# A change to a kernel

A Trainium2 kernel in raw Bass. Each change is traced through the code before it is run; then its result is given, and at the end why.

## The inputs

From the reference program:

~~~python
kernel_name = 'mk_adj_preln_d1_adj_r2_2ffb13'
_drawn_inputs = setup_inputs
def setup_inputs(seed: int=0):
    np.random.seed(seed)
    _w = jnp.asarray
    def _rec_inputs():
        import jax
        import jax.numpy as jnp
        _gk = jax.random.key(seed)
        x = -0.0001538 + 1 * jax.random.normal(jax.random.fold_in(_gk, 1), (64, 128, 384), jnp.float32)
        _a = jax.random.bernoulli(jax.random.fold_in(_gk, 2), 0.125, (64, 128, 128))
        _af = _a.astype(jnp.float32)
        _af = _af * jax.random.uniform(jax.random.fold_in(_gk, 3), (64, 128, 128), jnp.float32, 0.05, 0.999992)
        adj = _af
        return (x, adj)
    x, adj = _rec_inputs()
    def _L0_gnn_setup():
        import jax, jax.numpy as jnp
        import numpy as np
        B, N, D, H = (8, 512, 384, 12)
        HD = D // H
        def _split_heads(x):
            b, n, _ = x.shape
            return x.reshape(b, n, H, HD).transpose(0, 2, 1, 3)
        key = jax.random.key(seed)
        ks = jax.random.split(key, 10)
        input_graph = jax.random.normal(ks[0], (B, N, D), dtype=jnp.float32)
        u = jax.random.uniform(ks[1], (B, N, N), dtype=jnp.float32)
        keep = jax.random.uniform(ks[2], (B, N, N)) < 0.15
        adj = jnp.where(keep, u, 0.0)
        s = 1.0 / np.sqrt(D)
        Wq = jax.random.normal(ks[3], (D, D), dtype=jnp.float32) * s
        bq = jnp.zeros((D,), dtype=jnp.float32)
        Wk = jax.random.normal(ks[4], (D, D), dtype=jnp.float32) * s
        bk = jnp.zeros((D,), dtype=jnp.float32)
        Wv = jax.random.normal(ks[5], (D, D), dtype=jnp.float32) * s
        bv = jnp.zeros((D,), dtype=jnp.float32)
        beta = jnp.asarray(0.1, dtype=jnp.float32)
        return {'input_graph': input_graph, 'adj': adj, 'Wq': Wq, 'bq': bq, 'Wk': Wk, 'bk': bk, 'Wv': Wv, 'bv': bv, 'beta': beta}
    _L0_gnn_all = _L0_gnn_setup()
    _L0_gnn_in = {k: v for k, v in _L0_gnn_all.items() if k in ('Wq', 'bq', 'Wk', 'bk', 'Wv', 'bv', 'beta')}
    del _L0_gnn_all
    return {'x': x, 'adj': adj, 'L0_gnn_Wq': _L0_gnn_in['Wq'], 'L0_gnn_bq': _L0_gnn_in['bq'], 'L0_gnn_Wk': _L0_gnn_in['Wk'], 'L0_gnn_bk': _L0_gnn_in['bk'], 'L0_gnn_Wv': _L0_gnn_in['Wv'], 'L0_gnn_bv': _L0_gnn_in['bv'], 'L0_gnn_beta': _L0_gnn_in['beta']}
def setup_inputs(seed=0):
    import zlib
    import numpy as np
    out = dict(_drawn_inputs(seed))
    spreads = {'L0_gnn_bq': (0.0, 0.8), 'L0_gnn_bk': (0.0, 0.8), 'L0_gnn_bv': (0.0, 0.1)}
    factors = {}
    for name, (base, spread) in spreads.items():
        noise = np.random.default_rng([zlib.crc32(name.encode()), seed]).standard_normal(out[name].shape)
        drawn = base * np.exp(spread * noise) if base else spread * noise
        out[name] = jnp.asarray(drawn.astype(out[name].dtype))
    for name, factor in factors.items():
        out[name] = (out[name] * factor).astype(out[name].dtype)
    return out
~~~

## The kernel

This version passes the check below.

~~~python
from contextlib import ExitStack
import concourse.bass as bass
from concourse import mybir
F32 = mybir.dt.float32
F32R = mybir.dt.float32r
ALU = mybir.AluOpType
ACT = mybir.ActivationFunctionType
AX = mybir.AxisListType
HEADS = 12
GROUP = 4
EPS = 1e-5
MASKED = -9.0e15
RING = 4
QK_UNITS = 6
STRETCH_1 = [[(0, 0, 5)], [(1, 4, 9)], [(3, 0, 5)], [(4, 5, 9)]]
STRETCH_2 = [[(0, 5, 9), (1, 0, 4)], [(2, 0, 9)], [(3, 5, 9), (4, 0, 5)], [(5, 0, 9)]]
STORE_1 = [[], [1], [2], [4]]
STORE_2 = [[0], [], [3], [5]]
def gnn_attention(nc, x, adj, wq, bq, wk, bk, wv, bv, beta, out):
    B, N, D = x.shape
    HD = D // HEADS
    P = 128
    KC = D // P
    HC = P // HD
    NG = B // GROUP
    SCALE = float(HD) ** -0.5
    assert N == P and D % P == 0 and P % HD == 0 and KC == 3 and HC == 4 and NG == 16
    FIRST_LOOP, LAST_LOOP = 2, NG - 3
    x_v = x.rearrange("(g s) t d -> t g s d", s=GROUP)
    adj_v = adj.rearrange("(g s) q k -> q g s k", s=GROUP)
    with ExitStack() as ctx:
        def sb(name, shape, dt=F32):
            return ctx.enter_context(nc.sbuf_tensor(name, shape, dt))
        def pb(name, shape):
            return ctx.enter_context(nc.psum_tensor(name, shape, F32))
        def sem(name):
            return ctx.enter_context(nc.semaphore(name))
        w_raw = sb("w_raw", [P, KC, 3 * D])
        w_hi = sb("w_hi", [P, KC, 3 * D], F32R)
        w_lo = sb("w_lo", [P, KC, 3 * D], F32R)
        ident = sb("ident", [P, P])
        bq_raw = sb("bq_raw", [P, KC])
        bq_scaled = sb("bq_scaled", [P, KC])
        bk_col = sb("bk_col", [P, KC])
        bv_rows = sb("bv_rows", [P, D])
        beta_col = sb("beta_col", [P, 1])
        minus_half = sb("minus_half", [P, 1])
        eps_col = sb("eps_col", [P, 1])
        x_ring = sb("x_ring", [P, RING * GROUP * D])
        bn6 = sb("bn6", [P, GROUP, 6])
        meanvar = sb("meanvar", [P, GROUP, 2])
        var_eps = sb("var_eps", [P, GROUP])
        rstd = sb("rstd", [P, GROUP])
        xhat = sb("xhat", [P, GROUP, D])
        h_hi = [sb(f"h_hi{i}", [P, KC, GROUP * N], F32R) for i in range(2)]
        h_lo = [sb(f"h_lo{i}", [P, KC, GROUP * N], F32R) for i in range(2)]
        qk = [sb(f"qk{i}", [P, QK_UNITS, GROUP * N]) for i in range(2)]
        adj_in = [sb(f"adj_in{i}", [P, GROUP, N]) for i in range(2)]
        mask_term = sb("mask_term", [P, N])
        bias = [sb(f"bias{i}", [P, GROUP, N]) for i in range(2)]
        probs = sb("probs", [P, 2, HC, KC, N])
        v = sb("v", [P, 2, D])
        negmax = sb("negmax", [P, 2, HEADS])
        rowsum = sb("rowsum", [P, 2, HEADS])
        rinv = sb("rinv", [P, HEADS])
        probsT = sb("probsT", [P, KC, HC * N])
        outT = sb("outT", [P, D])
        y = sb("y", [P, 2, D])
        S_ps = pb("S_ps", [P, HC, 512])
        PT_ps = pb("PT_ps", [P, 2, 512])
        G_ps = pb("G_ps", [P, 2, 512])
        v_ps = S_ps[:, 1, 0:D]
        outT_ps = PT_ps[:, 1, 0:D]
        out_ps = PT_ps[:, 1, 0:D]
        w_loaded, const_loaded = [sem(f"w_loaded{c}") for c in range(3)], sem("const_loaded")
        ident_zeroed, ident_ready = sem("ident_zeroed"), sem("ident_ready")
        consts_set = sem("consts_set")
        w_hi_ready, w_lo_ready = sem("w_hi_ready"), sem("w_lo_ready")
        bq_ready = sem("bq_ready")
        x_loaded = [sem(f"x_loaded{i}") for i in range(2)]
        adj_loaded = [sem(f"adj_loaded{i}") for i in range(2)]
        bn6_ready, stats_ready, eps_added, rstd_ready = sem("bn6_ready"), sem("stats_ready"), sem("eps_added"), sem("rstd_ready")
        xhat_ready, hT_in_psum = sem("xhat_ready"), sem("hT_in_psum")
        h_hi_stored, h_lo_stored = sem("h_hi_stored"), sem("h_lo_stored")
        qk_in_psum, qk_stored = sem("qk_in_psum"), sem("qk_stored")
        mask_ready, bias_ready = sem("mask_ready"), sem("bias_ready")
        v_in_psum, v_stored = sem("v_in_psum"), sem("v_stored")
        scores_in_psum, masked, negmax_ready = sem("scores_in_psum"), sem("masked"), sem("negmax_ready")
        probs_ready = [sem(f"probs_ready{m}") for m in range(KC)]
        pT_in_psum = [sem(f"pT_in_psum{m}") for m in range(KC)]
        pT_stored = [sem(f"pT_stored{m}") for m in range(KC)]
        pv_done, outT_stored, out_in_psum = sem("pv_done"), sem("outT_stored"), sem("out_in_psum")
        rinv_ready, normalised, y_ready = sem("rinv_ready"), sem("normalised"), sem("y_ready")
        out_written = [sem(f"out_written{i}") for i in range(2)]
        class Slot:
            def __init__(self, i, off, s):
                self.i, self.off, self.s = i, off, s
                self.static = isinstance(i, int)
                n = 2 * i + off if self.static else FIRST_LOOP
                self.T = -1 <= n <= NG - 2
                self.L = self.T and not (n == NG - 2 and s == GROUP - 1) and not (n == -1 and s < GROUP - 1)
                self.P = 0 <= n <= NG - 1
                self.A = 1 <= n <= NG
                self.E = 0 <= 4 * (n - 1) + s - 1 < B
                self.O = 0 <= 4 * (n - 1) + s - 2 < B
                self.par = off % 2
                self.t = self.count(1)
                self.a = self.count(-1)
                self.e = self.a - 1
                self.o = self.a - 2
                if self.static and not self.T:
                    self.t = B
            def count(self, d):
                return 8 * self.i + (4 * (self.off + d) + self.s)
            def groups(self, d):
                return 2 * self.i + (self.off + d)
            def pairs(self, d):
                return self.i + ((self.off + d) // 2 + 1)
            def units(self, u):
                return 12 * self.i + (QK_UNITS * self.off + u)
            def ring(self, d, s=0):
                half, low = (self.off + d) // 2, (self.off + d) % 2
                return ((self.i + half) % (RING // 2)) * (2 * GROUP * D) + (low * GROUP + s) * D
        def started(count):
            return not isinstance(count, int) or count > 0
        def hT_bank(z):
            return S_ps[:, 0 if z.A else z.s, 0:D]
        def slots(eng, body):
            for n in range(-1, FIRST_LOOP):
                for s in range(GROUP):
                    body(Slot(n // 2, n % 2, s))
            with eng.Fori(FIRST_LOOP // 2, (LAST_LOOP + 1) // 2) as i:
                for off in range(2):
                    for s in range(GROUP):
                        body(Slot(i, off, s))
            for n in range(LAST_LOOP + 1, NG + 1):
                for s in range(GROUP):
                    body(Slot(n // 2, n % 2, s))
            for s in range(2):
                body(Slot((NG + 1) // 2, (NG + 1) % 2, s))
        block = ctx.enter_context(nc.Block())
        @block.sync
        def _(sp):
            sp.dma_start(x_ring[:, 0:GROUP * D].rearrange("p (s d) -> p s d", s=GROUP), x_v[:, 0, :, :]).then_inc(x_loaded[0], 16)
            for c, w in enumerate((wq, wk, wv)):
                sp.dma_start(w_raw[:, :, c * D:(c + 1) * D], w.rearrange("(k p) n -> p k n", p=P)).then_inc(w_loaded[c], 16)
            with nc.allow_non_contiguous_dma(reason="bias columns, once"):
                sp.dma_start(bq_raw[:, :], bq.rearrange("(m p) -> p m", p=P)).then_inc(const_loaded, 16)
                sp.dma_start(bk_col[:, :], bk.rearrange("(m p) -> p m", p=P)).then_inc(const_loaded, 16)
            sp.dma_start(bv_rows[:, :], bv.rearrange("(a n) -> a n", a=1).broadcast_to([P, D])).then_inc(const_loaded, 16)
            sp.dma_start(beta_col[:, :], beta.rearrange("(a n) -> a n", a=1).broadcast_to([P, 1])).then_inc(const_loaded, 16)
            sp.dma_start(x_ring[:, GROUP * D:2 * GROUP * D].rearrange("p (s d) -> p s d", s=GROUP), x_v[:, 1, :, :]).then_inc(x_loaded[1], 16)
            def slot(z):
                if z.O:
                    sp.wait_ge(y_ready, z.o + 1)
                    sp.dma_start(out[bass.ds(z.o, 1), :, :].rearrange("b t d -> t (b d)"),
                                 y[:, z.s % 2, :]).then_inc(out_written[z.s % 2], 16)
                if z.T and z.s == 0:
                    if started(z.groups(0)):
                        sp.wait_ge(bias_ready, z.count(0))
                    sp.dma_start(adj_in[(z.par + 1) % 2][:, :, :],
                                 adj_v[:, bass.ds(z.groups(1), 1), :, :].rearrange("q g s k -> q (g s) k")).then_inc(adj_loaded[(z.par + 1) % 2], 16)
                if z.T and z.s == 1 and not (z.static and (z.groups(2) >= NG or z.groups(2) < 2)):
                    sp.wait_ge(stats_ready, z.count(0))
                    if started(z.o + 1):
                        sp.wait_ge(y_ready, z.o + 1)
                    sp.dma_start(x_ring[:, bass.ds(z.ring(2), GROUP * D)].rearrange("p (s d) -> p s d", s=GROUP),
                                 x_v[:, bass.ds(z.groups(2), 1), :, :].rearrange("t g s d -> t (g s) d")).then_inc(x_loaded[z.par], 16)
            slots(sp, slot)
            for q in out_written:
                sp.wait_ge(q, 16 * B // 2)
        @block.gpsimd
        def _(pool):
            nc.gpsimd.memset(minus_half[:, :], -0.5).then_inc(consts_set, 1)
            nc.gpsimd.memset(eps_col[:, :], EPS).then_inc(consts_set, 1)
            nc.gpsimd.memset(ident[:, :], 0.0).then_inc(ident_zeroed, 1)
            pool.wait_ge(ident_zeroed, 1)
            nc.gpsimd.affine_select(out=ident[:, :], in_=ident[:, :], compare_op=ALU.not_equal, fill=1.0, base=0,
                                    pattern=[[-1, P]], channel_multiplier=1).then_inc(ident_ready, 1)
            pool.wait_ge(consts_set, 2)
            def deviation(q, s):
                pool.wait_ge(stats_ready, q + 1)
                nc.gpsimd.tensor_tensor(var_eps[:, s:s + 1], meanvar[:, s, 1:2], eps_col[:, :], ALU.add).then_inc(eps_added, 1)
                pool.wait_ge(eps_added, q + 1)
                if started(q - 3):
                    pool.wait_ge(xhat_ready, q - 3)
                nc.gpsimd.tensor_tensor(rstd[:, s:s + 1], var_eps[:, s:s + 1], minus_half[:, :], ALU.pow).then_inc(rstd_ready, 1)
            def slot(z):
                if z.static and z.T and not z.P and z.s == 0:
                    for s in range(GROUP):
                        deviation(s, s)
                if z.O:
                    at = z.ring(-1, z.s - 2) if z.s >= 2 else z.ring(-2, GROUP - 2 + z.s)
                    pool.wait_ge(normalised, z.o + 1)
                    nc.gpsimd.tensor_tensor(y[:, z.s % 2, :], y[:, z.s % 2, :], x_ring[:, bass.ds(at, D)], ALU.add).then_inc(y_ready, 1)
                if z.L:
                    deviation(z.t + 1, (z.s + 1) % GROUP)
            slots(pool, slot)
        @block.scalar
        def _(act):
            def weights_high(c):
                act.wait_ge(w_loaded[c], 16)
                nc.scalar.copy(w_hi[:, :, c * D:(c + 1) * D], w_raw[:, :, c * D:(c + 1) * D]).then_inc(w_hi_ready, 1)
            weights_high(0)
            weights_high(1)
            def exponentials(z, m):
                e = (z.s - 1) % 2
                if m == 0:
                    act.wait_ge(negmax_ready, z.e + 1)
                    if started(z.e - 1):
                        act.wait_ge(rinv_ready, z.e - 1)
                for j in range(HC):
                    p = probs[:, e, j, m, :]
                    last = nc.scalar.activation(p, p, ACT.Exp, bias=negmax[:, e, j * KC + m:j * KC + m + 1],
                                                accum_out=rowsum[:, e, m * HC + j:m * HC + j + 1])
                last.then_inc(probs_ready[m], 1)
            def store_probsT(z, m):
                act.wait_ge(pT_in_psum[m], z.e + 1)
                if m == 0 and started(z.e):
                    act.wait_ge(pv_done, z.e)
                nc.scalar.copy(probsT[:, m, :], PT_ps[:, m % 2, :]).then_inc(pT_stored[m], 1)
            def store_qk(z, u):
                act.wait_ge(qk_in_psum, z.units(u + 1))
                if started(z.count(-1) - z.s):
                    act.wait_ge(scores_in_psum, z.count(-1) - z.s)
                if u < KC:
                    nc.scalar.activation(qk[z.par][:, u, :], G_ps[:, u % 2, :], ACT.Identity, bias=bq_scaled[:, u:u + 1],
                                         scale=SCALE).then_inc(qk_stored, 1)
                else:
                    nc.scalar.activation(qk[z.par][:, u, :], G_ps[:, u % 2, :], ACT.Identity,
                                         bias=bk_col[:, u - KC:u - KC + 1]).then_inc(qk_stored, 1)
            def high_part(z):
                act.wait_ge(hT_in_psum, z.t + 1)
                if z.A:
                    act.wait_ge(v_in_psum, z.a + 1)
                nc.scalar.activation(h_hi[(z.par + 1) % 2][:, :, z.s * N:(z.s + 1) * N],
                                     hT_bank(z).rearrange("p (k t) -> p k t", k=KC), ACT.Relu).then_inc(h_hi_stored, 1)
            def slot(z):
                if z.T and not z.P:
                    high_part(z)
                if z.E:
                    exponentials(z, 0)
                    exponentials(z, 1)
                    store_probsT(z, 0)
                    exponentials(z, 2)
                if z.P:
                    for u in STORE_1[z.s]:
                        store_qk(z, u)
                if z.E:
                    store_probsT(z, 1)
                if z.T and z.P:
                    high_part(z)
                if z.E:
                    store_probsT(z, 2)
                if z.P:
                    for u in STORE_2[z.s]:
                        store_qk(z, u)
                if z.static and z.T and not z.P and z.s == GROUP - 1:
                    weights_high(2)
                    act.wait_ge(const_loaded, 64)
                    nc.scalar.mul(bq_scaled[:, :], bq_raw[:, :], SCALE).then_inc(bq_ready, 1)
                    act.wait_ge(bq_ready, 1)
            slots(act, slot)
        @block.vector
        def _(dve):
            def weights_low(c):
                dve.wait_ge(w_hi_ready, c + 1)
                ws = slice(c * D, (c + 1) * D)
                nc.vector.tensor_tensor(w_lo[:, :, ws], w_raw[:, :, ws], w_hi[:, :, ws].bitcast(F32), ALU.subtract).then_inc(w_lo_ready, 1)
            def moments(q, at, s):
                nc.vector.bn_stats(bn6[:, s, :], x_ring[:, bass.ds(at, D)]).then_inc(bn6_ready, 1)
            def statistics(q, s):
                dve.wait_ge(bn6_ready, 1).then_inc(bn6_ready, -1)
                nc.vector.bn_aggr(meanvar[:, s, :], bn6[:, s, :]).then_inc(stats_ready, 1)
            def normalise(z):
                dve.wait_ge(rstd_ready, z.t + 1)
                if started(z.t - 3):
                    dve.wait_ge(hT_in_psum, z.t - 3)
                nc.vector.tensor_scalar(xhat[:, z.s, :], x_ring[:, bass.ds(z.ring(1, z.s), D)], meanvar[:, z.s, 0:1],
                                        rstd[:, z.s:z.s + 1], ALU.subtract, ALU.mult).then_inc(xhat_ready, 1)
            def low_part(z):
                hs = slice(z.s * N, (z.s + 1) * N)
                dve.wait_ge(h_hi_stored, z.t + 1)
                nc.vector.scalar_tensor_tensor(out=h_lo[(z.par + 1) % 2][:, :, hs], in0=hT_bank(z).rearrange("p (k t) -> p k t", k=KC),
                                               scalar=0.0, in1=h_hi[(z.par + 1) % 2][:, :, hs].bitcast(F32),
                                               op0=ALU.max, op1=ALU.subtract).then_inc(h_lo_stored, 1)
            def mask_terms(z):
                if z.s == 0:
                    dve.wait_ge(adj_loaded[z.par], 16 * z.pairs(0))
                if started(z.count(0)):
                    dve.wait_ge(bias_ready, z.count(0))
                nc.vector.tensor_scalar(mask_term[:, :], adj_in[z.par][:, z.s, :], 0.0, MASKED, ALU.is_le, ALU.mult).then_inc(mask_ready, 1)
            def mask_bias(z):
                if z.static and z.groups(0) == 0 and z.s == 0:
                    dve.wait_ge(const_loaded, 64)
                dve.wait_ge(mask_ready, z.count(0) + 1)
                nc.vector.scalar_tensor_tensor(out=bias[z.par][:, z.s, :], in0=adj_in[z.par][:, z.s, :], scalar=beta_col[:, 0:1],
                                               in1=mask_term[:, :], op0=ALU.mult, op1=ALU.add).then_inc(bias_ready, 1)
            def slot(z):
                if z.static and z.T and not z.P:
                    if z.s == 0:
                        dve.wait_ge(x_loaded[0], 16)
                        group = [Slot(z.i, z.off, s) for s in range(GROUP)]
                        for w in group:
                            moments(w.t, w.ring(1, w.s), w.s)
                            statistics(w.t, w.s)
                        for w in group:
                            normalise(w)
                        weights_low(0)
                elif z.T:
                    if z.O:
                        dve.wait_ge(pv_done, z.o + 1)
                        if started(z.o):
                            dve.wait_ge(out_in_psum, z.o)
                        nc.vector.tensor_copy(outT[:, :], outT_ps).then_inc(outT_stored, 1)
                    normalise(z)
                elif z.O:
                    dve.wait_ge(pv_done, z.o + 1)
                    dve.wait_ge(out_in_psum, z.o)
                    nc.vector.tensor_copy(outT[:, :], outT_ps).then_inc(outT_stored, 1)
                if z.O:
                    dve.wait_ge(probs_ready[2], z.o + 1)
                    if started(z.o):
                        dve.wait_ge(normalised, z.o)
                    nc.vector.reciprocal(rinv[:, :], rowsum[:, z.s % 2, :]).then_inc(rinv_ready, 1)
                if z.A:
                    a = z.s % 2
                    dve.wait_ge(scores_in_psum, z.a + 1)
                    dve.wait_ge(bias_ready, z.a + 1)
                    if started(z.a - 1):
                        dve.wait_ge(pT_in_psum[2], z.a - 1)
                    nc.vector.tensor_tensor(probs[:, a, :, :, :], S_ps[:, :, 0:KC * N].rearrange("p j (m k) -> p j m k", m=KC),
                                            bias[(z.par + 1) % 2][:, z.s, :].unsqueeze(1).unsqueeze(1).broadcast_to([P, HC, KC, N]),
                                            ALU.add).then_inc(masked, 1)
                if z.O:
                    dve.wait_ge(rinv_ready, z.o + 1)
                    dve.wait_ge(out_in_psum, z.o + 1)
                    done = 4 * z.i + (2 * (z.off - 1) + (z.s - 2) // 2)
                    if started(done):
                        dve.wait_ge(out_written[z.s % 2], 16 * done)
                    nc.vector.tensor_tensor(y[:, z.s % 2, :].rearrange("p (h d) -> p h d", d=HD), out_ps.rearrange("p (h d) -> p h d", d=HD),
                                            rinv[:, :].unsqueeze(2).broadcast_to([P, HEADS, HD]), ALU.mult).then_inc(normalised, 1)
                if z.A:
                    dve.wait_ge(masked, z.a + 1)
                    nc.vector.tensor_reduce(negmax[:, a, :], probs[:, a, :, :, :].rearrange("p j m k -> p (j m) k"), axis=AX.X,
                                            op=ALU.max, negate=True).then_inc(negmax_ready, 1)
                    dve.wait_ge(v_in_psum, z.a + 1)
                    if started(z.a - 1):
                        dve.wait_ge(pv_done, z.a - 1)
                    nc.vector.tensor_tensor(v[:, a, :], v_ps, bv_rows[:, :], ALU.add).then_inc(v_stored, 1)
                if z.L:
                    nxt = z.ring(1, z.s + 1) if z.s < GROUP - 1 else z.ring(2)
                    if z.s == GROUP - 1:
                        dve.wait_ge(x_loaded[z.par], 16 * z.pairs(2))
                    moments(z.t + 1, nxt, (z.s + 1) % GROUP)
                if z.P:
                    mask_terms(z)
                if z.L:
                    statistics(z.t + 1, (z.s + 1) % GROUP)
                if z.P:
                    mask_bias(z)
                if z.T:
                    low_part(z)
                if z.static and z.T and not z.P and z.s == GROUP - 1:
                    weights_low(1)
                    weights_low(2)
            slots(dve, slot)
        @block.tensor
        def _(pe):
            pe.wait_ge(ident_ready, 1)
            def terms(par, k, cols, rows):
                hi, lo = h_hi[par], h_lo[par]
                return ((w_hi[:, k, cols], hi[:, k, rows]), (w_lo[:, k, cols], hi[:, k, rows]), (w_hi[:, k, cols], lo[:, k, rows]))
            def project(z, u, first, last):
                pairs = [t for k in range(KC) for t in terms(z.par, k, slice(u * P, (u + 1) * P), slice(0, GROUP * N))]
                if first == 0:
                    if u == 0:
                        pe.wait_ge(h_lo_stored, z.count(1) - z.s)
                    if z.static and z.units(u) in (0, KC):
                        pe.wait_ge(w_lo_ready, 1 + u // KC)
                    if started(z.units(u - 1)):
                        pe.wait_ge(qk_stored, z.units(u - 1))
                for n in range(first, last):
                    mm = nc.tensor.matmul(G_ps[:, u % 2, :], pairs[n][0], pairs[n][1], start=(n == 0), stop=(n == len(pairs) - 1))
                if last == len(pairs):
                    mm.then_inc(qk_in_psum, 1)
            def scores(z):
                if started(z.a):
                    pe.wait_ge(masked, z.a)
                    pe.wait_ge(v_stored, z.a)
                pe.wait_ge(h_lo_stored, z.t)
                if z.s == 0:
                    pe.wait_ge(qk_stored, z.units(-1))
                ts = slice(z.s * N, (z.s + 1) * N)
                qk_a = qk[(z.par + 1) % 2]
                for m in range(KC):
                    if z.s == 0 and m == KC - 1:
                        pe.wait_ge(qk_stored, z.units(0))
                    for j in range(HC):
                        rs = slice(j * HD, (j + 1) * HD)
                        last = nc.tensor.matmul(S_ps[:, j, m * N:(m + 1) * N], qk_a[rs, m, ts], qk_a[rs, KC + m, ts],
                                                start=True, stop=True, tile_position=(j * HD, 0))
                last.then_inc(scores_in_psum, 1)
            def probs_times_v(z):
                pe.wait_ge(v_stored, z.o + 1)
                pe.wait_ge(pT_stored[2], z.o + 1)
                for m in range(KC):
                    for j in range(HC):
                        h = m * HC + j
                        last = nc.tensor.matmul(outT_ps[j * HD:(j + 1) * HD, m * N:(m + 1) * N], v[:, z.s % 2, h * HD:(h + 1) * HD],
                                                probsT[:, m, j * N:(j + 1) * N], start=True, stop=True, tile_position=(0, j * HD))
                last.then_inc(pv_done, 1)
            def transpose_probs(z, m):
                pe.wait_ge(probs_ready[m], z.e + 1)
                if m == 0 and started(z.e):
                    pe.wait_ge(pT_stored[2], z.e)
                elif m == 1 and started(z.e):
                    pe.wait_ge(normalised, z.e)
                elif m == 2:
                    pe.wait_ge(pT_stored[0], z.e + 1)
                for j in range(HC):
                    last = nc.tensor.transpose(PT_ps[:, m % 2, j * N:(j + 1) * N], probs[:, (z.s - 1) % 2, j, m, :], ident[:, :])
                last.then_inc(pT_in_psum[m], 1)
            def transpose_out(z):
                pe.wait_ge(outT_stored, z.o + 1)
                for m in range(KC):
                    last = nc.tensor.transpose(out_ps[:, m * N:(m + 1) * N], outT[:, m * N:(m + 1) * N], ident[:, :])
                last.then_inc(out_in_psum, 1)
            def values(z):
                pe.wait_ge(masked, z.a + 1)
                if z.static and z.a == 0:
                    pe.wait_ge(w_lo_ready, 3)
                pairs = [(hh, ww) for k in range(KC)
                         for ww, hh in terms((z.par + 1) % 2, k, slice(2 * D, 3 * D), slice(z.s * N, (z.s + 1) * N))]
                for n, (hh, ww) in enumerate(pairs):
                    last = nc.tensor.matmul(v_ps, hh, ww, start=(n == 0), stop=(n == len(pairs) - 1))
                last.then_inc(v_in_psum, 1)
            def transpose_xhat(z):
                pe.wait_ge(xhat_ready, z.t + 1)
                if z.A:
                    pe.wait_ge(masked, z.a + 1)
                elif started(z.t - 3):
                    pe.wait_ge(h_lo_stored, z.t - 3)
                for k in range(KC):
                    last = nc.tensor.transpose(hT_bank(z)[:, k * N:(k + 1) * N], xhat[:, z.s, k * P:(k + 1) * P], ident[:, :])
                last.then_inc(hT_in_psum, 1)
            def slot(z):
                if z.T and not z.P:
                    transpose_xhat(z)
                if z.O:
                    probs_times_v(z)
                if z.A:
                    scores(z)
                if z.E:
                    transpose_probs(z, 0)
                if z.O:
                    transpose_out(z)
                if z.P:
                    for part in STRETCH_1[z.s]:
                        project(z, *part)
                if z.A:
                    values(z)
                if z.E:
                    transpose_probs(z, 1)
                if z.T and z.P:
                    transpose_xhat(z)
                if z.E:
                    transpose_probs(z, 2)
                if z.P:
                    for part in STRETCH_2[z.s]:
                        project(z, *part)
            slots(pe, slot)
_INS = ['x', 'adj', 'L0_gnn_Wq', 'L0_gnn_bq', 'L0_gnn_Wk', 'L0_gnn_bk', 'L0_gnn_Wv', 'L0_gnn_bv', 'L0_gnn_beta']
def kernel(**inputs):
    import numpy as _np
    import concourse.bacc as _bacc
    from concourse import mybir as _mybir
    from concourse.bass_utils import run_bass_kernel_spmd as _run
    nc = _bacc.Bacc("TRN2", target_bir_lowering=False, num_devices=1)
    arrays, args = {}, []
    for name in _INS:
        a = _np.ascontiguousarray(inputs[name])
        if a.ndim == 0:
            a = a.reshape(1)
        arrays[f"in_{name}_dram"] = a
        args.append(nc.dram_tensor(f"in_{name}_dram", a.shape, _mybir.dt.from_np(a.dtype), kind="ExternalInput").ap())
    out = nc.dram_tensor("out_0_dram", inputs["x"].shape, _mybir.dt.from_np(_np.dtype("float32")), kind="ExternalOutput").ap()
    gnn_attention(nc, *args, out)
    r = _run(nc, [arrays], core_ids=[0])
    return r.results[0]["out_0_dram"]
~~~

## The check

Each version is built for the chip and then run in the instruction-level simulator with its race detector on. The run must end, and the outputs must be finite and agree with the reference within bounds. A version can fail by a data race, a semaphore race, a deadlock, NaN or inf, wrong values, a read of memory that it has not written, or a refusal by the build. The simulator fills memory that was never written with NaN and refuses most reads of bytes that still belong to an earlier tile.

## Change 1, to the kernel above

~~~diff
--- before.py
+++ after.py
@@ -16,6 +16,7 @@
 STRETCH_2 = [[(0, 5, 9), (1, 0, 4)], [(2, 0, 9)], [(3, 5, 9), (4, 0, 5)], [(5, 0, 9)]]
 STORE_1 = [[], [1], [2], [4]]
 STORE_2 = [[0], [], [3], [5]]
+WARM = [8, 2, 2, 2, 4]
 def gnn_attention(nc, x, adj, wq, bq, wk, bk, wv, bv, beta, out):
     B, N, D = x.shape
     HD = D // HEADS
@@ -75,8 +76,9 @@
         w_loaded, const_loaded = [sem(f"w_loaded{c}") for c in range(3)], sem("const_loaded")
         ident_zeroed, ident_ready = sem("ident_zeroed"), sem("ident_ready")
         consts_set = sem("consts_set")
-        w_hi_ready, w_lo_ready = sem("w_hi_ready"), sem("w_lo_ready")
+        w_hi_ready, w_lo_first, w_lo_ready = sem("w_hi_ready"), sem("w_lo_first"), sem("w_lo_ready")
         bq_ready = sem("bq_ready")
+        x_first = [sem(f"x_first{i}") for i in range(GROUP)]
         x_loaded = [sem(f"x_loaded{i}") for i in range(2)]
         adj_loaded = [sem(f"adj_loaded{i}") for i in range(2)]
         bn6_ready, stats_ready, eps_added, rstd_ready = sem("bn6_ready"), sem("stats_ready"), sem("eps_added"), sem("rstd_ready")
@@ -141,15 +143,22 @@
         block = ctx.enter_context(nc.Block())
         @block.sync
         def _(sp):
-            sp.dma_start(x_ring[:, 0:GROUP * D].rearrange("p (s d) -> p s d", s=GROUP), x_v[:, 0, :, :]).then_inc(x_loaded[0], 16)
-            for c, w in enumerate((wq, wk, wv)):
+            def load_first(q):
+                sp.dma_start(x_ring[:, q * D:(q + 1) * D], x[q, :, :]).then_inc(x_first[q], 16)
+            def load_weights(c, w):
                 sp.dma_start(w_raw[:, :, c * D:(c + 1) * D], w.rearrange("(k p) n -> p k n", p=P)).then_inc(w_loaded[c], 16)
+            for q in range(GROUP - 1):
+                load_first(q)
+            load_weights(0, wq)
+            load_first(GROUP - 1)
             with nc.allow_non_contiguous_dma(reason="bias columns, once"):
                 sp.dma_start(bq_raw[:, :], bq.rearrange("(m p) -> p m", p=P)).then_inc(const_loaded, 16)
                 sp.dma_start(bk_col[:, :], bk.rearrange("(m p) -> p m", p=P)).then_inc(const_loaded, 16)
             sp.dma_start(bv_rows[:, :], bv.rearrange("(a n) -> a n", a=1).broadcast_to([P, D])).then_inc(const_loaded, 16)
             sp.dma_start(beta_col[:, :], beta.rearrange("(a n) -> a n", a=1).broadcast_to([P, 1])).then_inc(const_loaded, 16)
             sp.dma_start(x_ring[:, GROUP * D:2 * GROUP * D].rearrange("p (s d) -> p s d", s=GROUP), x_v[:, 1, :, :]).then_inc(x_loaded[1], 16)
+            load_weights(1, wk)
+            load_weights(2, wv)
             def slot(z):
                 if z.O:
                     sp.wait_ge(y_ready, z.o + 1)
@@ -185,10 +194,21 @@
                 if started(q - 3):
                     pool.wait_ge(xhat_ready, q - 3)
                 nc.gpsimd.tensor_tensor(rstd[:, s:s + 1], var_eps[:, s:s + 1], minus_half[:, :], ALU.pow).then_inc(rstd_ready, 1)
+            def weights_low(first, last):
+                pool.wait_ge(w_hi_ready, min(last, QK_UNITS + 1))
+                ws = slice(first * P, last * P)
+                nc.gpsimd.tensor_tensor(w_lo[:, :, ws], w_raw[:, :, ws], w_hi[:, :, ws].bitcast(F32), ALU.subtract).then_inc(w_lo_ready, 1)
             def slot(z):
                 if z.static and z.T and not z.P and z.s == 0:
                     for s in range(GROUP):
                         deviation(s, s)
+                    weights_low(1, 2)
+                    weights_low(2, 3)
+                if z.static and z.P and z.groups(0) == 0:
+                    if z.s < GROUP - 1:
+                        weights_low(KC + z.s, KC + z.s + 1)
+                    else:
+                        weights_low(QK_UNITS, 3 * KC)
                 if z.O:
                     at = z.ring(-1, z.s - 2) if z.s >= 2 else z.ring(-2, GROUP - 2 + z.s)
                     pool.wait_ge(normalised, z.o + 1)
@@ -198,11 +218,11 @@
             slots(pool, slot)
         @block.scalar
         def _(act):
-            def weights_high(c):
-                act.wait_ge(w_loaded[c], 16)
-                nc.scalar.copy(w_hi[:, :, c * D:(c + 1) * D], w_raw[:, :, c * D:(c + 1) * D]).then_inc(w_hi_ready, 1)
-            weights_high(0)
-            weights_high(1)
+            def weights_high(first, last):
+                act.wait_ge(w_loaded[first // KC], 16)
+                ws = slice(first * P, last * P)
+                nc.scalar.copy(w_hi[:, :, ws], w_raw[:, :, ws]).then_inc(w_hi_ready, 1)
+            weights_high(0, 1)
             def exponentials(z, m):
                 e = (z.s - 1) % 2
                 if m == 0:
@@ -256,17 +276,23 @@
                     for u in STORE_2[z.s]:
                         store_qk(z, u)
                 if z.static and z.T and not z.P and z.s == GROUP - 1:
-                    weights_high(2)
+                    weights_high(1, 2)
+                    weights_high(2, 3)
                     act.wait_ge(const_loaded, 64)
                     nc.scalar.mul(bq_scaled[:, :], bq_raw[:, :], SCALE).then_inc(bq_ready, 1)
                     act.wait_ge(bq_ready, 1)
+                    weights_high(3, 4)
+                if z.static and z.P and z.groups(0) == 0 and z.s < GROUP - 1:
+                    if z.s < 2:
+                        weights_high(KC + 1 + z.s, KC + 2 + z.s)
+                    else:
+                        weights_high(QK_UNITS, 3 * KC)
             slots(act, slot)
         @block.vector
         def _(dve):
-            def weights_low(c):
-                dve.wait_ge(w_hi_ready, c + 1)
-                ws = slice(c * D, (c + 1) * D)
-                nc.vector.tensor_tensor(w_lo[:, :, ws], w_raw[:, :, ws], w_hi[:, :, ws].bitcast(F32), ALU.subtract).then_inc(w_lo_ready, 1)
+            def first_weights_low():
+                dve.wait_ge(w_hi_ready, 1)
+                nc.vector.tensor_tensor(w_lo[:, :, 0:P], w_raw[:, :, 0:P], w_hi[:, :, 0:P].bitcast(F32), ALU.subtract).then_inc(w_lo_first, 1)
             def moments(q, at, s):
                 nc.vector.bn_stats(bn6[:, s, :], x_ring[:, bass.ds(at, D)]).then_inc(bn6_ready, 1)
             def statistics(q, s):
@@ -299,14 +325,15 @@
             def slot(z):
                 if z.static and z.T and not z.P:
                     if z.s == 0:
-                        dve.wait_ge(x_loaded[0], 16)
                         group = [Slot(z.i, z.off, s) for s in range(GROUP)]
                         for w in group:
+                            dve.wait_ge(x_first[w.s], 16)
                             moments(w.t, w.ring(1, w.s), w.s)
                             statistics(w.t, w.s)
-                        for w in group:
-                            normalise(w)
-                        weights_low(0)
+                            if w.s > 0:
+                                normalise(group[w.s - 1])
+                        normalise(group[-1])
+                        first_weights_low()
                 elif z.T:
                     if z.O:
                         dve.wait_ge(pv_done, z.o + 1)
@@ -351,7 +378,7 @@
                 if z.L:
                     nxt = z.ring(1, z.s + 1) if z.s < GROUP - 1 else z.ring(2)
                     if z.s == GROUP - 1:
-                        dve.wait_ge(x_loaded[z.par], 16 * z.pairs(2))
+                        dve.wait_ge(x_loaded[z.par], 16 * z.pairs(2 if z.par else 0))
                     moments(z.t + 1, nxt, (z.s + 1) % GROUP)
                 if z.P:
                     mask_terms(z)
@@ -361,9 +388,6 @@
                     mask_bias(z)
                 if z.T:
                     low_part(z)
-                if z.static and z.T and not z.P and z.s == GROUP - 1:
-                    weights_low(1)
-                    weights_low(2)
             slots(dve, slot)
         @block.tensor
         def _(pe):
@@ -376,8 +400,10 @@
                 if first == 0:
                     if u == 0:
                         pe.wait_ge(h_lo_stored, z.count(1) - z.s)
-                    if z.static and z.units(u) in (0, KC):
-                        pe.wait_ge(w_lo_ready, 1 + u // KC)
+                    if z.static and z.units(u) == 0:
+                        pe.wait_ge(w_lo_first, 1)
+                    elif z.static and z.groups(0) == 0:
+                        pe.wait_ge(w_lo_ready, u)
                     if started(z.units(u - 1)):
                         pe.wait_ge(qk_stored, z.units(u - 1))
                 for n in range(first, last):
@@ -429,7 +455,7 @@
             def values(z):
                 pe.wait_ge(masked, z.a + 1)
                 if z.static and z.a == 0:
-                    pe.wait_ge(w_lo_ready, 3)
+                    pe.wait_ge(w_lo_ready, QK_UNITS)
                 pairs = [(hh, ww) for k in range(KC)
                          for ww, hh in terms((z.par + 1) % 2, k, slice(2 * D, 3 * D), slice(z.s * N, (z.s + 1) * N))]
                 for n, (hh, ww) in enumerate(pairs):
@@ -444,9 +470,15 @@
                 for k in range(KC):
                     last = nc.tensor.transpose(hT_bank(z)[:, k * N:(k + 1) * N], xhat[:, z.s, k * P:(k + 1) * P], ident[:, :])
                 last.then_inc(hT_in_psum, 1)
+            def warm(count):
+                for _ in range(count):
+                    nc.tensor.matmul(G_ps[:, 1, 0:P], ident[:, :], ident[:, :], start=True, stop=True)
             def slot(z):
                 if z.T and not z.P:
+                    warm(WARM[z.s])
                     transpose_xhat(z)
+                    if z.s == GROUP - 1:
+                        warm(WARM[GROUP])
                 if z.O:
                     probs_times_v(z)
                 if z.A:
~~~

### Trace

1. The hunks in order.
- `WARM = [8, 2, 2, 2, 4]`: new global.
- Semaphores: adds `w_lo_first` and four `x_first`.
- SP: group 0 of x arrives as four `[128,384]` loads on `x_first[q]`; wk and wv move behind the constants and group 1.
- Pool: new `weights_low(first, last)` for columns 128 to 1151 of `w_lo`, in six pieces on `w_lo_ready`.
- ACT: `weights_high` in seven pieces on `w_hi_ready`.
- DVE: `first_weights_low` on columns 0:128; prologue interleaved; `x_loaded` wait changed to `pairs(2 if z.par else 0)`; old low parts removed.
- PE: new waits in `project` and `values`; `warm` writes `G_ps[:, 1, 0:P]`.

2. SP and `x_loaded`. Group 0 no longer increments `x_loaded[0]`. Does any wait still count it? The only wait left is in `z.L` at s=3, for group n+2.
- n=-1 (i=-1, off=1): `pairs(2)` = -1+(3//2+1) = 1, so `x_loaded[1]` >= 16: group 1.
- n=0 (i=0): `pairs(0)` = 1, so `x_loaded[0]` >= 16: group 2, now the first load on that semaphore.
- n=1: `pairs(2)` = 2, so 32: groups 1 and 3.
- n=6 (i=3): `pairs(0)` = 4, groups 2, 4, 6, 8: exactly group 8.
- n=12 (i=6): 7, groups 2 to 14. n=13: `pairs(2)` = 8, groups 1 to 15.
All counts match.

3. Can two loads in flight share `x_loaded[0]`? Group 4 is issued at n=2, s=1 after `stats_ready >= z.count(0)` = 9. The ninth statistic belongs to group 2, and DVE had waited for group 2 before it. The Trainium skill (DMA: Bandwidth & Descriptors) warns that shared increments may mix; here the earlier load has been consumed. Group 3, issued at n=1, waits for 5 statistics, the fifth being from group 1. Each `x_first[q]` serves one DMA.

4. DVE prologue. The slot is n=-1, `t` = -8+8+s = s, and `ring(1, s)`: half=(1+1)//2=1, (-1+1)%2=0, low=0, so the offset is s*D. That is where `load_first(s)` writes. `x_first[s]` >= 16 precedes each `moments`. Is `normalise(group[w.s-1])` able to wait for ever? It needs `rstd_ready >= t+1`; Pool's `deviation(0,0)` needs only `stats_ready >= 1`, already issued, and so on through 3. `meanvar` is read after bn_aggr on the same queue, but the path stats_ready, Pool, rstd_ready covers completion. `bn6_ready` still goes 0, 1, 0 in each pair.

5. Overwrite of those x bytes. Group 4 lands on ring slot 0 at n=2, s=1 after `stats_ready` 9 and `y_ready >= z.o+1` = 4(1)+1-2+1 = 4. Four residuals mean that Pool has read all four samples of group 0, and the normalised chain puts the DVE reads before that. Nothing is left open by the split load.

6. ACT's count. `weights_high(0,1)` gives 1 before the slots. At n=-1, s=3: (1,2), (2,3), (3,4) give 2, 3, 4. At n=0: s=0 (4,5) gives 5, s=1 (5,6) gives 6, s=2 (6,9) gives 7. `w_loaded[first // KC]`: 0,0,0,1,1,1,2, which matches the columns of wq, wk and wv.

7. Pool's count. `min(last, 7)`: (1,2) waits for 2; (2,3) 3; (3,4) 4; (4,5) 5; (5,6) 6; (6,9) 7. Each number is the increment of the copy covering its slice. `w_lo_ready` runs 1, 2 in the prologue, then 3, 4, 5, 6 at n=0, s=0..3. Pool reads w_raw transitively after the load, since ACT waited for it. Operands all lie in SBUF, with equal shapes `[128,3,128]` or `[128,3,384]`; output is F32R, inputs F32. The Trainium skill does not say that Pool may not write F32R; elementwise tensor_tensor itself is ordinary there.

8. PE waits. Unit 0 waits for `w_lo_first` 1, which follows `w_hi_ready` 1. Units 1 to 5 of group 0 wait for `w_lo_ready` u: unit 1 needs piece (1,2), count 1; unit 3 needs (3,4), count 3; unit 5 needs (5,6), count 5. Each u starts in exactly one part with first==0, so no part skips its wait. `values` at n=1, s=0 waits for 6, piece (6,9). The w_hi slice of each unit is ordered through the same chain. Later groups read finished weights.

9. Is there a cycle through the new waits? Pool n=-1 s=0 stops for `w_hi_ready` 2. ACT reaches that after four `high_part`, which need PE transposes, which need xhat 1 to 4, which need rstd 1 to 4: those are issued by Pool before its stop. ACT also waits `const_loaded` and `w_loaded[1]`, which SP issues without waits. DVE at s=0 needs `w_hi_ready` 1 only. Pool then does `deviation(4)`, on DVE's fifth statistic, itself on group 1 and no weights.

10. n=0 trips. Pool s=1 waits for 5, which ACT gives after `high_part` (t=4, rstd 5: done) and `store_qk(0)`. PE needs only `w_lo_first` for unit 0. ACT s=1 needs unit 1 (`w_lo_ready` 1) and t=5, rstd 6, Pool `deviation(5)` in s=0. It then gives 6. ACT s=2 stores units 2 and 3; unit 3 needs count 3 from Pool s=0; `high_part` t=6 needs rstd 7, from Pool s=1 after count 5. It gives 7. PE's unit 4 start needs 4, from Pool s=1; unit 5 needs 5, from Pool s=2, which waits for 6 from ACT s=1. Pool s=3 takes 7, then `deviation(8)` feeds n=1. Every dependency points to an earlier slot or an earlier part of the slot.

11. Overlap on w_hi and w_lo. ACT writes columns 512:640 while PE reads 0:256 and Pool reads 384:512: disjoint bytes. DVE writes w_lo 0:128 and Pool the rest; no slice has two writers.

12. Warm matmuls. Operands are `ident`, F32 in SBUF, after `ident_ready`; the output is 128 fp32 columns in bank 1 of `G_ps`. Could ACT be reading this bank? Its first read there is unit 1, after `qk_in_psum` 2, long after all 18 warm matmuls. Later writer: unit 1 with `start=(n == 0)`, on PE too. The Trainium skill (TensorE: Matmul & The Clock Gate) has matmuls completing in program order, and both use the full array, so no row tiles differ. The start flag overwrites the identity data. Index: s 0..3 plus `WARM[GROUP]` = `WARM[4]`, inside five entries; only n=-1 satisfies `z.T and not z.P`.

13. Removed waits: DVE's `w_hi_ready` 2 and 3 went with their subtractions; DVE read nothing else of the weights. Its `const_loaded` wait before beta remains, and `bv_rows` is first read at n=1, after it. Seven more... the semaphore growth is five names, small against the 256 on the core, of which some are reserved.

14. Weighing. No count disagrees, no cycle was found, and the bytes have one ordered writer each. The riskiest new access is PE reading `w_lo` written piecewise by Pool, closed by `pe.wait_ge(w_lo_ready, u)`; the shifted x count is closed by `pairs(2 if z.par else 0)`. The small remaining doubt is the F32R output on Pool. The forecast is a pass.

Verdict before the run: it passes the check (chance of passing: 91 in 100).

### Result

The version passed the check. It also gave the right result on a Trainium2 chip.

## Why change 1 passed

A near version failed with a semaphore race:

~~~text
SemaphoreRace: DVE (I-1292) waits for semaphore $114 x_loaded0 >= 16, which can be met by SP (I-56) (incremented it to 16) and also by SP (I-67) (incremented it to 32): on hardware the wait may pass after either.
~~~

From that version to this one:

~~~diff
--- before.py
+++ after.py
@@ -79,5 +79,5 @@
         w_hi_ready, w_lo_first, w_lo_ready = sem("w_hi_ready"), sem("w_lo_first"), sem("w_lo_ready")
         bq_ready = sem("bq_ready")
-        x_first = [sem(f"x_first{i}") for i in range(GROUP - 1)]
+        x_first = [sem(f"x_first{i}") for i in range(GROUP)]
         x_loaded = [sem(f"x_loaded{i}") for i in range(2)]
         adj_loaded = [sem(f"adj_loaded{i}") for i in range(2)]
@@ -145,6 +145,5 @@
         def _(sp):
             def load_first(q):
-                landed = x_first[q] if q < GROUP - 1 else x_loaded[0]
-                sp.dma_start(x_ring[:, q * D:(q + 1) * D], x[q, :, :]).then_inc(landed, 16)
+                sp.dma_start(x_ring[:, q * D:(q + 1) * D], x[q, :, :]).then_inc(x_first[q], 16)
             def load_weights(c, w):
                 sp.dma_start(w_raw[:, :, c * D:(c + 1) * D], w.rearrange("(k p) n -> p k n", p=P)).then_inc(w_loaded[c], 16)
@@ -329,5 +328,5 @@
                         group = [Slot(z.i, z.off, s) for s in range(GROUP)]
                         for w in group:
-                            dve.wait_ge(x_first[w.s] if w.s < GROUP - 1 else x_loaded[0], 16)
+                            dve.wait_ge(x_first[w.s], 16)
                             moments(w.t, w.ring(1, w.s), w.s)
                             statistics(w.t, w.s)
@@ -380,5 +379,5 @@
                     nxt = z.ring(1, z.s + 1) if z.s < GROUP - 1 else z.ring(2)
                     if z.s == GROUP - 1:
-                        dve.wait_ge(x_loaded[z.par], 16 * z.pairs(2))
+                        dve.wait_ge(x_loaded[z.par], 16 * z.pairs(2 if z.par else 0))
                     moments(z.t + 1, nxt, (z.s + 1) % GROUP)
                 if z.P:
~~~

The change could most easily have broken at the wait for sample 3 of group 0. `load_first` gives each early load its own semaphore, `.then_inc(x_first[q], 16)`, and DVE waits with `dve.wait_ge(x_first[w.s], 16)`.

In the near version sample 3 landed on `x_loaded[0]`, and DVE waited for it with `>= 16`. SP issues group 2, also on `x_loaded[0]`, at n=0, s=1 after only `stats_ready >= 1`, which is sample 0's statistic. Nothing put that load after the wait for sample 3, or after the increment of sample 3's load. The message shows this pair: I-56 takes `x_loaded0` to 16 and I-67 to 32; likely I-56 is sample 3's load and I-67 group 2's. Here group 2 is the first load on `x_loaded[0]`.

The counts then move. `16 * z.pairs(2 if z.par else 0)` gives 16 at n=0 and 112 at n=12, matching the seven even groups 2 to 14. Group 4 comes only after `stats_ready >= 9`, past the wait for group 2.

The rule comes from the message; the DMA page supports it with its warning about two DMAs in flight on one semaphore.

The trace in hindsight. The forecast was right. Steps 2 and 3 decided it: the counts 16, 16, 32, 64, and the gates 9 and 5 that keep two loads off one semaphore. Step 3 also noted that each `x_first[q]` serves one DMA, which is what the near version lacked. It did not work out that group 2 is gated only by `stats_ready >= 1`.

The recount agrees: seven `w_hi_ready` increments, six on `w_lo_ready`, 18 warm matmuls, `y_ready` 4.

Step 7's open doubt, an F32R output on Pool, is settled by the build, the simulator and the chip run. No step rested on left-out lines.

To carry over. When one bulk load is split and its pieces get semaphores, check each semaphore for a later load whose gates put it neither after the wait for the earlier piece nor after that piece's increment. Recount every later wait on a semaphore that loses or gains an increment.
